# A change to a kernel

A Trainium2 kernel in raw Bass. Each change is traced through the code before it is run; then its result is given, and at the end why.

## The inputs

From the reference program:

~~~python
kernel_name = 'mk_decoder_preln_d1_seqx_r4_06ee3f'
~~~

The reference program's inputs, by name, type and shape:

~~~text
x: float32 [2, 1024, 256]
ctx_1024: float32 [2, 77, 256]
mask_BxS2_ik0: int32 [2, 77]
L0_attn_W_in: float32 [256, 4096]
L0_attn_b_in: float32 [4096]
L0_attn_W_out: float32 [1024, 256]
L0_attn_b_out: float32 [256]
L0_xattn_Wq: float32 [256, 256]
L0_xattn_bq: float32 [256]
L0_xattn_Wk: float32 [256, 256]
L0_xattn_bk: float32 [256]
L0_xattn_Wv: float32 [256, 256]
L0_xattn_bv: float32 [256]
L0_xattn_Wo: float32 [256, 256]
L0_xattn_bo: float32 [256]
L0_ffn_gate_w: float32 [8, 256]
L0_ffn_rms_w: float32 [256]
L0_ffn_W1: float32 [8, 704, 256]
L0_ffn_W2: float32 [8, 704, 256]
L0_ffn_W3: float32 [8, 256, 704]
~~~

## The kernel

This version passes the check below. Parts that the changes do not touch are left out, as marked.

~~~python
from contextlib import ExitStack
import concourse.bass as bass
from concourse import mybir
ALU = mybir.AluOpType
ACT = mybir.ActivationFunctionType
AX = mybir.AxisListType
F32 = mybir.dt.float32
F32R = mybir.dt.float32r
BF16 = mybir.dt.bfloat16
U32 = mybir.dt.uint32
P = 128
B, T, D = 2, 1024, 256
H, DH = 16, 64
DC = D // P
NT = B * T // P
SB = T // P
HALF = T // 2
PAIRS = B * H // 2
QP = H // 2
NB = 2 * SB
# ... lines 21 to 27 stand in the diff
XH, XD = 16, D // 16
KC = 77
HPB = 4
HPC = XH // DC
XK = XH * KC
XCH = -(-XK // P)
XROWS = tuple(min(P, XK - P * j) for j in range(XCH))
HEAD0 = tuple(P * j // KC for j in range(XCH))
HEADS = tuple((P * j + XROWS[j] - 1) // KC - HEAD0[j] + 1 for j in range(XCH))
XSLOT = tuple(sum(HEADS[:j]) for j in range(XCH + 1))
# ... lines 38 to 42 left out
ET = 2 * NT + E
# ... lines 44 to 78 left out
def program(nc, x, ctx_t, mask, w_in, b_in, w_out, w_x, b_cols, rows_in, gate_w, w1, w2, w3, consts, r_consts, out):
    with ExitStack() as ctx:
        def sb(name, shape, dt=F32):
            return ctx.enter_context(nc.sbuf_tensor(name, shape, dt))
# ... lines 83 to 86 left out
        ps_s = psum("ps_s", [P, 2, T])
        ps_o = psum("ps_o", [P, T])
        ps_p = psum("ps_p", [P, T])
        h_t = nc.dram_tensor("h_t", [PAIRS, P, T], F32, kind="Internal").ap()
# ... lines 91 to 93 left out
        xn_hi = sb("xn_hi", [P, DC, B * T], F32R)
        xn_lo = sb("xn_lo", [P, DC, B * T], F32R)
# ... lines 96 to 106 left out
        head_rows = sb("head_rows", [P, 2, T])
        qk, g_r = head_rows[:, 0], head_rows[:, 1]
        qk_sq = sb("qk_sq", [P, T])
        k_sq = sb("k_sq", [P, T])
        q_hi = sb("q_hi", [P, T], F32R)
        k_hi = sb("k_hi", [P, T], F32R)
        q_lo = sb("q_lo", [P, T], F32R)
        k_lo = sb("k_lo", [P, T], F32R)
        k_step = sb("k_step", [P, T])
        k2 = sb("k2", [P, NB])
        norms = sb("norms", [P, T])
# ... lines 118 to 128 stand in the diff
        eps_ln = sb("eps_ln", [P, 1])
        w_x_sb = sb("w_x_sb", [P, 4, DC, D])
        ctx3 = norms[:, 0:DC * B * 3 * KC].rearrange("p (c b k) -> p c b k", c=DC, b=B)
        b_qk_x = sb("b_qk_x", [P, 2 * DC])
        brow = sb("brow", [P, 4, D])
        mask_i = sb("mask_i", [P, B * KC], mybir.dt.int32)
        mask_f = sb("mask_f", [P, B, KC])
# ... lines 136 to 155 left out
        o_t = qk_sq[:, 0:D].rearrange("p (c t) -> p c t", t=P)
        xin = qk_sq[:, D:2 * D]
        sq_junk = qk_sq[:, 2 * D:3 * D]
        y_n = qk_sq[:, 3 * D:4 * D]
# ... lines 160 to 216 left out
        past = take(ET * (E - 1)).rearrange("p (i e) -> p i e", e=E - 1)
        tab_f = take(2 * ET + 10)
        base = take(NT * E).rearrange("p (n e) -> p n e", e=E)
        pick = take(NT * E).rearrange("p (n e) -> p n e", e=E)
        slot_f = take(2 * NT)
        hl_f = take(4 * NT)
        assert room_at[0] <= tile_at + H // 2 * D
# ... lines 224 to 230 stand in the diff
        tok_put = sb("tok_put", [P, 2], U32)
        pairs_i = sb("pairs_i", [P, 1], mybir.dt.int32)
        tab_i = sb("tab_i", [P, 2 * ET + 10], mybir.dt.int32)
        slot_i = sb("slot_i", [P, 2 * NT], U32)
        hl_i = sb("hl_i", [P, 4 * NT], U32)
        tok_i = sb("tok_i", [P, ET], U32)
        tok_now = sb("tok_now", [P, 2], U32)
        names = ("x_in", "xb_in", "cst_in", "c_in", "fill_s", "fill_ok", "xnb_ok", "max8_ok", "at_ok", "stats_ok", "aggr_ok", "std_ok", "rstd_ok", "xn_ok", "tr_ok", "xnt_ok",
                 "qk_in", "vg_in", "wqk_ok", "wvg_ok", "xh_ok", "x2_in", "q_proj", "k_proj", "v_proj", "g_proj", "k2_mm",
                 "v_turned", "s_ready", "av_blk", "sum_mm", "q_ok", "k_cp", "vt_ok", "g_ok", "hi_ok", "split_ok", "step_ok", "k2_ok",
                 "v_ok", "max_ok", "h_ok", "sqq_ok", "sqk_ok", "add0_ok", "add_ok", "addb_ok", "gr_ok", "sqrt_ok", "ln_ok", "w_ok", "rln_ok", "r_ok", "h_out",
                 "eps_ok", "oraw_ok", "wo_in", "bp_ok",
# ... lines 243 to 252 left out
        S_ = type("Sems", (), s)
# ... lines 254 to 258 left out
        def _(sp):
            sp.dma_start(x_first[0], x[0].rearrange("(n p) d -> p n d", p=P)).then_inc(S_.x_in, 16)
            sp.dma_start(cst[:], consts).then_inc(S_.cst_in, 16)
            def load_weights(p, q, kind, raw, landed, split):
                if not (isinstance(p, int) and p == 0):
                    sp.wait_ge(S_.x_in, 16)
                    sp.wait_ge(split, 2 * p)
                src = w_in.rearrange("(c p) (q h k n) -> p c q h k n", p=P, h=2, k=2, n=P)
                for c in range(DC):
                    sp.dma_start(raw[:, c], src[:, c, bass.ds(q, 1), :, kind, :].rearrange(
                        "p q h n -> p (q h) n")).then_inc(landed, 16)
            def load_qk(p, q):
                load_weights(p, q, 0, raw_qk, S_.qk_in, S_.wqk_ok)
            def load_vg(p, q):
                load_weights(p, q, 1, raw_vg, S_.vg_in, S_.wvg_ok)
# ... lines 274 to 280 stand in the diff
                    src = b_in[k // 2, (k % 2) * DH:(k % 2 + 1) * DH]
                    sp.dma_start(b_all[h * DH:(h + 1) * DH, k], src).then_inc(S_.cst_in, 16)
            sp.dma_start(x_first[1], x[1].rearrange("(n p) d -> p n d", p=P)).then_inc(S_.xb_in, 16)
            load_vg(0, 0)
            sp.wait_ge(S_.zero_ok, 1)
            sp.dma_start(y_rows[NT * P:], zeros).then_inc(S_.zero_out, 16)
            sp.dma_start(acc[NT * P:], zeros).then_inc(S_.zero_out, 16)
            load_qk(1, 1)
# ... lines 289 to 301 left out
            with sp.Fori(1, QP - 4) as p:
# ... lines 303 to 308 left out
            with sp.Fori(QP - 3, PAIRS - 4) as p:
# ... lines 310 to 332 left out
            def tile_rows(i):
                src = h_t.rearrange("(b q) p t -> b p q t", b=B)[bass.ds((i >> 3) & 1, 1), :, :, bass.ds((i & 7) * P, P)]
                return src.rearrange("b p q t -> p (b q) t")
            def load_tile(src, par):
                sp.dma_start(h_tile[:, par], src).then_inc((S_.ht_in, S_.ht_odd)[par], 16)
            def store_rows(i):
                sp.wait_ge(S_.x_in, 16)
                sp.wait_ge(S_.y_ok, i + 1)
                sp.dma_start(y_rows[bass.ds(i * P, P)], y_n).then_inc(S_.yr_out, 16)
                sp.wait_ge(S_.x_in, 16)
                sp.wait_ge(S_.base_ok, i + 1)
                base_rows = x_sb[:, bass.ds(i, 1), :].rearrange("p a d -> p (a d)")
                sp.dma_start(acc[bass.ds(i * P, P)], base_rows).then_inc(S_.ab_out, 16)
            def load_expert(e, slot):
                for k, w in enumerate((w1, w2)):
                    sp.dma_start(w12[:, slot, k], w[bass.ds(e, 1)].rearrange("e (c p) n -> p (e c) n", p=P)).then_inc(S_.e_in, 16)
                sp.dma_start(w3_sb[:, slot, 0:NC - 1], w3[bass.ds(e, 1), 0:(NC - 1) * P].rearrange(
                    "e (n p) d -> p (e n) d", p=P)).then_inc(S_.e_in, 16)
                sp.dma_start(w3_sb[0:DE - (NC - 1) * P, slot, NC - 1], w3[bass.ds(e, 1), (NC - 1) * P:DE].rearrange(
# ... lines 352 to 354 left out
            sp.wait_ge(S_.h_out, 16 * PAIRS // B)
# ... lines 356 to 362 left out
            sp.wait_ge(S_.h_out, 16 * PAIRS)
# ... lines 364 to 372 left out
            with sp.Fori(1, E // 2) as e2:
                for slot in range(2):
                    used = sp.value_load(tab_i[0:1, bass.ds(2 * ET + 2 * e2 + slot - 1, 1)], min_val=1, max_val=ET)
# ... lines 376 to 386 left out
        def _(pe):
            def turn_rows(k):
# ... lines 389 to 392 left out
                else:
# ... lines 394 to 397 left out
                    dst = ps_o[:, (k % 2) * HALF:(k % 2 + 1) * HALF]
# ... lines 399 to 420 left out
            def project_step(out, hi, lo, p, k, i):
                th, n, c = i // (3 * DC), i // DC % 3, i % DC
                w, xn_part = ((hi, xn_hi), (lo, xn_hi), (hi, xn_lo))[n]
                tok = ((p >> 3) & 1) * T + th * HALF
                return pe.matmul(out[:, th * HALF:(th + 1) * HALF], w[:, c, k, :], xn_part[:, c, bass.ds(tok, HALF)],
                                 start=n == c == 0, stop=n == 2 and c == DC - 1)
            STEPS = 2 * 3 * DC
            def project_qk(p, i0, i1, rows_before):
                for i in range(i0, i1):
                    if i == 0:
                        pe.wait_ge(S_.wqk_ok, 2 * p + 2)
                        if isinstance(p, int) and p == 1:
# ... lines 433 to 450 left out
            def norm_k(n, out):
                pe.wait_ge(S_.sqk_ok, n + 1)
                if not (isinstance(n, int) and n == 0):
                    pe.wait_ge(S_.max_ok, NB * n - 1)
                for b in range(SB):
                    mm = pe.matmul(out[:, 2 * b:2 * b + 2], k_sq[:, b * P:(b + 1) * P], cst[:, C_SK:C_SK + 2], start=True, stop=True)
                mm.then_inc(S_.k2_mm, 1)
            def project_v(n, keys):
                pe.wait_ge(S_.wvg_ok, 2 * n + 2)
                if keys is not None:
                    pe.wait_ge(S_.step_ok, keys)
                else:
                    pe.wait_ge(S_.q_ok, 1)
                for i in range(STEPS):
                    mm = project_step(ps_p, wvg_hi, wvg_lo, n, 0, i)
                mm.then_inc(S_.v_proj, 1)
            def project_g(n, out, keys=None):
                if keys is not None:
                    pe.wait_ge(S_.step_ok, keys)
                else:
                    pe.wait_ge(S_.max_ok, NB * n + NB)
                for i in range(STEPS):
                    mm = project_step(out, wvg_hi, wvg_lo, n, 1, i)
                mm.then_inc(S_.g_proj, 1)
            def turn_v(n):
                pe.wait_ge(S_.vt_ok, n + 1)
                if isinstance(n, int) and n == 0:
                    pe.wait_ge(S_.k2_ok, 1)
                else:
                    pe.wait_ge(S_.oraw_ok, n)
                for b in range(SB):
                    mm = pe.transpose(ps_o[:, b * P:(b + 1) * P], v_t[:, b * P:(b + 1) * P], ident)
                mm.then_inc(S_.v_turned, 1)
            def distances(n, b):
                fill = isinstance(n, int) and n == 0
# ... lines 486 to 511 left out
            def values(n, b):
# ... lines 513 to 516 left out
                for th in range(2):
                    t = slice(th * HALF, (th + 1) * HALF)
                    for h in range(2):
                        r = slice(h * DH, (h + 1) * DH)
                        mm = pe.matmul(ps_o[r, t], v_pair[:, b, r], wts[:, h, b, t], start=b == 0, stop=b == SB - 1)
# ... lines 522 to 534 left out
            def pair(p, first=False, ahead=2):
                if ahead == 0:
                    context()
                for b in range(SB):
                    values(p, b)
                    if ahead == 2:
                        project_qk(p + 2, QK_STEPS[b], QK_STEPS[b + 1], None if first else p)
                    if ahead >= 1:
                        distances(p + 1, b)
                if ahead >= 1:
                    if ahead == 1:
                        pe.wait_ge(S_.rln_ok, p)
                    project_v(p + 1, p + 3 if ahead == 2 else PAIRS)
                    project_g(p + 1, ps_s[:, 1])
                    turn_v(p + 1)
                row_sums(p, ahead >= 1)
                if ahead == 2:
                    norm_k(p + 2, ps_s[:, 0])
# ... lines 553 to 557 left out
            norm_k(0, ps_o)
# ... lines 559 to 572 left out
            pair(0, first=True)
            with pe.Fori(1, PAIRS - 2) as p:
                pair(p)
            pair(PAIRS - 2, ahead=1)
            pair(PAIRS - 1, ahead=0)
            bank_a, bank_b, bank_x = ps_o[:, 0:512], ps_o[:, 512:1024], ps_s[:, 1, 512:1024]
            def attn_out(i, par, q0, q1, n):
                if q0 == 0:
                    if n == 0:
                        pe.wait_ge(S_.oraw_ok, PAIRS)
# ... lines 583 to 606 left out
            def logits(i, n, m0, m1):
# ... lines 608 to 613 left out
                for m, (bank, at, h, heads) in enumerate(LOGITS[m0:m1], m0):
                    c, h0 = h // HPC, h % HPC
                    rhs = k_blk[:, bass.ds(((i >> 3) & 1) * DC + c, 1), h0:h0 + heads, :].rearrange("p a h k -> p (a h k)")
# ... lines 617 to 632 left out
            def x_values(i, e0, e1, n):
                if e0 == 0 and n >= 1:
                    pe.wait_ge(S_.x2_ok, i)
                for j in range(e0, e1):
# ... lines 637 to 643 left out
                    mm = pe.matmul(bank_x[:, HEAD0[j] * w:(HEAD0[j] + HEADS[j]) * w], p_t[0:XROWS[j], j, :],
                                   v_flat[0:XROWS[j], bass.ds((i >> 3) & 1, 1), XSLOT[j] * w:XSLOT[j + 1] * w],
# ... lines 646 to 713 left out
            with pe.Fori(2, NT // 2) as k:
# ... lines 715 to 733 left out
            def turn_in(i, par, k):
                pe.wait_ge((S_.yg_even, S_.yg_odd)[par], 16 * (k + 1))
                if not (isinstance(i, int) and i == 0):
                    pe.wait_ge(S_.ytt_ok, 2 * i)
                for c in range(DC):
                    mm = pe.transpose(ps_o[:, c * P:(c + 1) * P], y_in[:, par, c * P:(c + 1) * P], ident)
# ... lines 740 to 765 left out
            def down(i, par, slot, lead):
# ... lines 767 to 770 left out
                for n in range(NC):
                    m = min(P, DE - n * P)
                    mm = pe.matmul(ps_o[:, HALF:HALF + D], h_tt[0:m, par, n], w3_sb[0:m, bass.ds(slot, 1), n],
                                   start=n == 0, stop=n == NC - 1)
                mm.then_inc(S_.w3_mm, 1)
            def slot_of(i):
                return pe.value_load(tab_i[0:1, bass.ds(ET + i, 1)], min_val=0, max_val=1)
            def expert_tile(i, par, k, n, last=False):
                count = pe.value_load(tab_i[0:1, bass.ds(i, 1)], min_val=64, max_val=64 * E)
# ... lines 780 to 798 left out
            for k in range(2):
                pe.wait_ge(S_.ohw_ok, k + 1)
                for n in range(NT):
                    mm = pe.matmul(ps_o[:, 256:256 + 3 * ET], oh_lo[k][:, n], oh_w[k][:, :, n],
                                   start=k == n == 0, stop=k == 1 and n == NT - 1)
            mm.then_inc(S_.wslot_mm, 1)
            with pe.Fori(1, pairs - 1) as k:
# ... lines 806 to 812 left out
        def _(dve):
# ... lines 814 to 831 left out
            def turned_low(k):
                n, c = k // DC, k % DC
                src = ps_s[:, k // 2, (k % 2) * HALF:(k % 2 + 1) * HALF] if n < 2 else ps_o[:, (k % 2) * HALF:(k % 2 + 1) * HALF]
                dve.wait_ge(S_.xh_ok, k + 1)
                dve.tensor_tensor(xn_lo[:, c, n * HALF:(n + 1) * HALF], src, xn_hi[:, c, n * HALF:(n + 1) * HALF].bitcast(F32),
                                  ALU.subtract).then_inc(S_.xnt_ok, 1)
# ... lines 838 to 841 left out
            for i in range(SB):
                bn = dve.tensor_scalar(xn[0][:, i, :], x_first[0][:, i, :], mean_var[:, i, 0:1], rstd[:, i:i + 1],
                                       ALU.subtract, ALU.mult)
# ... lines 845 to 853 left out
            def bias(k, p):
                return b_pair[:, k, bass.ds(p & (QP - 1), 1)]
            def copy_q(n):
                dve.wait_ge(S_.q_proj, n + 1)
                if not (isinstance(n, int) and n == 0):
                    dve.wait_ge(S_.sqq_ok, n)
                dve.tensor_scalar(q32[:], ps_p[:], bias(0, n), -2.0, ALU.add, ALU.mult).then_inc(S_.q_ok, 1)
            def copy_k(n):
                dve.wait_ge(S_.k_proj, n + 1)
                if not (isinstance(n, int) and n == 0):
                    dve.wait_ge(S_.sqk_ok, n)
                src = ps_s[:, 1] if isinstance(n, int) and n == 0 else ps_p[:]
                dve.tensor_scalar(k32[:], src, bias(1, n), None, ALU.add).then_inc(S_.k_cp, 1)
                dve.tensor_scalar(k_step[:, 0:P], src[:, 0:P], bias(1, n), None, ALU.add)
                dve.wait_ge(S_.k_cp, n + 1)
                dve.scalar_tensor_tensor(out=k_step[:, P:], in0=src[:, P:], scalar=bias(1, n), in1=k32[:, 0:T - P],
                                         op0=ALU.add, op1=ALU.subtract).then_inc(S_.step_ok, 1)
            def split_high(n):
                dve.wait_ge(S_.q_ok, n + 1)
                dve.wait_ge(S_.step_ok, n + 1)
                dve.tensor_copy(q_hi[:], q32[:])
                dve.tensor_copy(k_hi[:], k_step[:]).then_inc(S_.hi_ok, 1)
            def split_low(n):
                dve.wait_ge(S_.hi_ok, n + 1)
                dve.tensor_tensor(q_lo[:], q32[:], q_hi[:].bitcast(F32), ALU.subtract)
                dve.tensor_tensor(k_lo[:], k_step[:], k_hi[:].bitcast(F32), ALU.subtract).then_inc(S_.split_ok, 1)
            def copy_k2(n):
                dve.wait_ge(S_.k2_mm, n + 1)
                dve.tensor_copy(k2[:], ps_o[:, 0:NB] if isinstance(n, int) and n == 0 else ps_s[:, 0, 0:NB]).then_inc(S_.k2_ok, 1)
            def copy_vt(n):
                dve.wait_ge(S_.v_proj, n + 1)
                dve.tensor_scalar(v_t[:], ps_p[:], bias(2, n), None, ALU.add).then_inc(S_.vt_ok, 1)
            def copy_g(n):
                dve.wait_ge(S_.g_proj, n + 1)
                g = vg[:, bass.ds(n & 1, 1)].rearrange("p a t -> p (a t)")
                dve.tensor_scalar(g, ps_p[:] if isinstance(n, int) and n == 0 else ps_s[:, 1], bias(3, n), None, ALU.add).then_inc(S_.g_ok, 1)
            def copy_v(n):
                dve.wait_ge(S_.v_turned, n + 1)
# ... lines 892 to 900 stand in the diff
                    dve.wait_ge(S_.sum_mm, n)
                for h in range(2):
                    dve.tensor_tensor(acc_w[:, h], wts[:, h, 0], wts[:, h, 1], ALU.add).then_inc(S_.add0_ok, 1)
            def add_second(n, b):
                dve.wait_ge(S_.w_ok, len(LOGS) * n + parts_until(LOGS, b))
                if b == 2:
                    dve.wait_ge(S_.add0_ok, 2 * n + 2)
                else:
                    dve.wait_ge(S_.addb_ok, NA * n + b - 2)
                dve.tensor_tensor(acc_w[:, 1], acc_w[:, 1], wts[:, 1, b], ALU.add).then_inc(S_.addb_ok, 1)
            def guard(n, b, free):
                if not (isinstance(n, int) and n == 0) and b <= 1:
# ... lines 913 to 918 left out
                for h in range(2):
                    dve.tensor_scalar(wts[:, h, b, :], ps_s[:, h, :], k2[:, 2 * b + h:2 * b + h + 1], 0.0,
                                      ALU.add, ALU.max).then_inc(S_.max_ok, 1)
            def guard_halves(b):
                for th in range(2):
                    t = slice(th * HALF, (th + 1) * HALF)
                    dve.wait_ge(S_.fill_s, 2 * b + th + 1)
                    for h in range(2):
                        g = dve.tensor_scalar(wts[:, h, b, t], ps_s[:, h, t], k2[:, 2 * b + h:2 * b + h + 1], 0.0, ALU.add, ALU.max)
                        if th:
                            g.then_inc(S_.max_ok, 1)
                        elif h:
                            g.then_inc(S_.fill_ok, 1)
            def gate(n):
# ... lines 933 to 939 stand in the diff
                dve.wait_ge(S_.kv_mm, 1)
                for b in range(B):
                    for c in range(DC):
                        kk = dve.tensor_scalar(k_raw[:, b * DC + c], ps_s[:, 0, (b * DC + c) * KC:(b * DC + c + 1) * KC],
                                               b_qk_x[:, DC + c:DC + c + 1], None, ALU.add)
                kk.then_inc(S_.k_ok, 1)
                dve.wait_ge(S_.k_ok, 1)
                for bc in range(B * DC):
                    dve.tensor_tensor(k_blk[:, bc], k_raw[:, bc].unsqueeze(1).broadcast_to([P, HPC, KC]),
                                      cst[:, C_HM:C_HM + HPC].unsqueeze(2).broadcast_to([P, HPC, KC]), ALU.mult)
                dve.wait_ge(S_.wqk_ok, 2 * PAIRS)
                dve.wait_ge(S_.wvg_ok, 2 * PAIRS)
                for b in range(B):
                    for j in range(XCH):
                        rows, h0, h1 = XROWS[j], HEAD0[j], HEAD0[j] + HEADS[j]
                        src = ps_s[0:rows, 1, b * HALF + XSLOT[j] * XD:b * HALF + XSLOT[j + 1] * XD]
                        vv = dve.tensor_tensor(v_blk[0:rows, b, XSLOT[j]:XSLOT[j + 1], 0:XD], src.rearrange("p (h d) -> p h d", d=XD),
                                               brow[0:rows, 1, h0 * XD:h1 * XD].rearrange("p (h d) -> p h d", d=XD), ALU.add)
# ... lines 958 to 960 left out
                for b in range(B):
                    for j in range(XCH):
                        rows, at = XROWS[j], slice(XSLOT[j], XSLOT[j + 1])
                        dve.tensor_copy(v_blk[0:rows, b, at, XD:XD + 1], member[0:rows, at])
                        vv = dve.tensor_tensor(v_blk[0:rows, b, at, 0:XD], v_blk[0:rows, b, at, 0:XD],
                                               member[0:rows, at].broadcast_to([rows, HEADS[j], XD]), ALU.mult)
                vv.then_inc(S_.kv_ok, 1)
            def pair(p, first=False, ahead=2):
                if ahead >= 1:
                    dve.wait_ge(S_.k2_ok, p + 2)
                add_first(p)
                if ahead == 0:
                    context()
# ... lines 974 to 980 stand in the diff
                    if 1 <= b < SB - 1:
                        add_second(p, b + 1)
                    if ahead >= 1:
                        guard(p + 1, b, NA * p + (b - 1) if b >= 2 else None)
                copy_values(p)
                if ahead == 2:
                    split_high(p + 2)
                if ahead >= 1:
                    copy_vt(p + 1)
                    copy_g(p + 1)
                    copy_v(p + 1)
# ... lines 992 to 997 stand in the diff
            copy_k(0)
            row_rstd(1)
            split_low(0)
            copy_k2(0)
            copy_vt(0)
            for b in range(SB):
                if b == 4:
                    dve.wait_ge(S_.zero_out, 32)
                guard_halves(b)
                if b == 0:
                    copy_v(0)
                if b == 3:
                    copy_q(1)
                    turned_low(4)
                    turned_low(5)
                if b == 4:
                    turned_low(6)
                    turned_low(7)
            copy_k(1)
            split_high(1)
            copy_g(0)
# ... lines 1019 to 1025 stand in the diff
            dve.wait_ge(S_.x2_in, 16)
            dve.tensor_tensor(x_sb, x_sb, brow[:, 0:1].broadcast_to([P, NT, D]), ALU.add).then_inc(S_.xb_ok, 1)
            bank_a, bank_b, bank_x = ps_o[:, 0:512], ps_o[:, 512:1024], ps_s[:, 1, 512:1024]
            def xt(i):
                return x_sb[:, bass.ds(i, 1), :].rearrange("p a d -> p (a d)")
            def residual(i, n):
                dve.wait_ge(S_.y_mm, i + 1)
                if n == 0:
# ... lines 1034 to 1036 left out
                dve.tensor_tensor(x1s, xt(i), bank_a[:, 0:D], ALU.add).then_inc(S_.x1_ok, 1)
# ... lines 1038 to 1044 left out
            def norm_x(i, n):
# ... lines 1046 to 1049 left out
                dve.tensor_scalar(xn2, x1s, mv2[:, 0, 0:1], r2[:, 0:1], ALU.subtract, ALU.mult).then_inc(S_.xn2_ok, 1)
# ... lines 1051 to 1053 left out
            def copy_xq(i):
                dve.wait_ge(S_.q_mm, i + 1)
                for c in range(DC):
                    q = dve.tensor_scalar(q_t[:, c], bank_b[:, c * P:(c + 1) * P], b_qk_x[:, c:c + 1], XD ** -0.5, ALU.add, ALU.mult)
                q.then_inc(S_.qt_ok, 1)
            def mask_max(i, n):
                m = mask_f[:, bass.ds((i >> 3) & 1, 1), :]
                def mask(r):
# ... lines 1062 to 1066 left out
                    dve.tensor_tensor(lg[:, h:h + heads, :],
                                      ps_s[:, bank // 2, at:at + heads * KC].rearrange("p (h k) -> p h k", k=KC),
                                      m.broadcast_to([P, heads, KC]), ALU.add).then_inc(S_.l_ok, 1)
# ... lines 1070 to 1086 left out
            def divide(i):
# ... lines 1088 to 1091 left out
                dve.tensor_tensor(o_x, av[:, :, 0:XD], den[:].unsqueeze(2).broadcast_to([P, XH, XD]), ALU.mult).then_inc(S_.o_ok, 1)
# ... lines 1093 to 1095 left out
            def residual2(i, n):
# ... lines 1097 to 1100 left out
                dve.tensor_tensor(x2s, xt(i), bank_x[:, 0:D], ALU.add).then_inc(S_.x2_ok, 1)
# ... lines 1102 to 1107 left out
            def norm_x2(i, n):
# ... lines 1109 to 1111 left out
                dve.tensor_scalar(xin, x2s, mv2[:, 1, 0:1], r2[:, 1:2], ALU.subtract, ALU.mult).then_inc(S_.xin_ok, 1)
            def expert_in(i, n):
# ... lines 1114 to 1116 left out
                dve.scalar_tensor_tensor(out=y_n, in0=xin, scalar=r2[:, 2:3], in1=brow[:, 3], op0=ALU.mult,
                                         op1=ALU.mult).then_inc(S_.y_ok, 1)
# ... lines 1119 to 1124 left out
            def best_two(i):
                dve.wait_ge(S_.gl_ok, i + 1)
                dve.tensor_copy(gl[:, bass.ds(i, 1), :].rearrange("p a e -> p (a e)"), g_now[:])
                dve.max(v_now[:], g_now[:]).then_inc(S_.max8_ok, 1)
                dve.wait_ge(S_.max8_ok, i + 1)
                dve.tensor_copy(top[:, bass.ds(i, 1), :].rearrange("p a e -> p (a e)"), v_now[:]).then_inc(S_.top_ok, 1)
                dve.max_index(at_now[:], v_now[:], g_now[:]).then_inc(S_.at_ok, 1)
                dve.wait_ge(S_.at_ok, i + 1)
                dve.tensor_copy(top_f[:, bass.ds(i, 1), :].rearrange("p a e -> p (a e)"), at_now[:, 0:2]).then_inc(S_.topf_ok, 1)
# ... lines 1134 to 1164 left out
            for t in range(4):
                step(t, t, s2=t >= 1, s3=t >= 2, s4=t >= 3, s5=False)
                if t == 0:
                    gate(PAIRS - 1)
                    dve.wait_ge(S_.h_ok, PAIRS)
            with dve.Fori(4, NT) as t:
# ... lines 1171 to 1179 left out
            dve.tensor_tensor(pw[:, 0], top[:, :, 1], top[:, :, 0], ALU.subtract).then_inc(S_.dlt_ok, 1)
# ... lines 1181 to 1186 left out
            dve.tensor_tensor(a17[:, 0:NT], w_full[:, 0], w_full[:, 1], ALU.add).then_inc(S_.a_ok, 1)
            dve.wait_ge(S_.pe_ok, 1)
            dve.tensor_scalar(pw[:, 2], pw[:, 1], 1.0, None, ALU.add).then_inc(S_.pw_ok, 1)
# ... lines 1190 to 1192 left out
            dve.tensor_tensor(pw[:, 4], pw[:, 3], pw[:, 1], ALU.mult).then_inc(S_.pw_ok, 1)
# ... lines 1194 to 1198 left out
            dve.tensor_reduce(nt_e, over, AX.X, ALU.add).then_inc(S_.rt_ok, 1)
            dve.wait_ge(S_.rt_ok, 2)
            dve.tensor_tensor(ex_t, nt_e.unsqueeze(1).broadcast_to([P, 9, E]),
                              rc[:, R_EXCL:R_EXCL + 9 * E].rearrange("p (k e) -> p k e", e=E), ALU.mult).then_inc(S_.rt_ok, 1)
            dve.wait_ge(S_.rt_ok, 3)
            dve.tensor_reduce(starts, ex_t, AX.X, ALU.add).then_inc(S_.rt_ok, 1)
            dve.wait_ge(S_.rt_ok, 4)
            dve.tensor_scalar(st128, starts[:, 0:E], float(P), None, ALU.mult).then_inc(S_.rt_ok, 1)
# ... lines 1207 to 1209 left out
            dve.tensor_tensor(base, ps_s[:, 0, 0:NT * E].rearrange("p (n e) -> p n e", e=E),
                              st128.unsqueeze(1).broadcast_to([P, NT, E]), ALU.add).then_inc(S_.rt_ok, 1)
            dve.wait_ge(S_.rt_ok, 7)
            dve.tensor_reduce(tab_f[:, 0:ET], past, AX.X, ALU.add).then_inc(S_.rt_ok, 1)
            dve.tensor_tensor(pick, w_full[:, 0], base, ALU.mult).then_inc(S_.rt_ok, 1)
            dve.wait_ge(S_.rt_ok, 9)
            dve.tensor_scalar(tab_f[:, 0:ET], tab_f[:, 0:ET], 1.0, 64.0, ALU.add, ALU.mult)
            dve.tensor_tensor(past, past, rc[:, R_SIGN:R_SIGN + E - 1].unsqueeze(1).broadcast_to([P, ET, E - 1]), ALU.mult)
            dve.tensor_reduce(slot_f[:, 0:NT], pick, AX.X, ALU.add).then_inc(S_.rt_ok, 1)
            dve.wait_ge(S_.rt_ok, 10)
            dve.tensor_reduce(tab_f[:, ET:2 * ET], past, AX.X, ALU.add)
            dve.tensor_copy(tab_f[:, 2 * ET:2 * ET + 9], starts)
            dve.tensor_scalar(tab_f[:, 2 * ET + 9:], starts[:, E:E + 1], -3.0, None, ALU.add)
            dve.tensor_tensor(pick, w_full[:, 1], base, ALU.mult).then_inc(S_.rt_ok, 1)
            dve.wait_ge(S_.rt_ok, 11)
            dve.tensor_reduce(slot_f[:, NT:], pick, AX.X, ALU.add).then_inc(S_.rt_ok, 1)
# ... lines 1226 to 1243 left out
            for k in range(2):
                dve.tensor_tensor(oh_hi[k][:, :, 1], oh_hi[k][:, :, 0],
                                  rc[:, R_TOK:R_TOK + NT].unsqueeze(2).broadcast_to([P, NT, ET]), ALU.mult)
                q = dve.tensor_scalar(oh_hi[k][:, :, 0], oh_hi[k][:, :, 0], rc[:, R_LANE:R_LANE + 1], None, ALU.mult)
            q.then_inc(S_.oh2_ok, 1)
            dve.wait_ge(S_.tok_mm, 1)
            dve.tensor_scalar(tab_f[:, 0:ET], ps_s[:, 0, 512 + ET:512 + 2 * ET], float(P), -1.0, ALU.mult, ALU.add)
            dve.tensor_scalar(tab_f[:, ET:2 * ET], ps_s[:, 0, 512:512 + ET], 0.0, rc[:, R_PAD:R_PAD + 1],
                              ALU.is_equal, ALU.mult).then_inc(S_.tok_ok, 1)
            dve.wait_ge(S_.tok_ok, 1)
            dve.tensor_tensor(tab_f[:, 0:ET], tab_f[:, 0:ET], tab_f[:, ET:2 * ET], ALU.add).then_inc(S_.tok_ok, 1)
            dve.wait_ge(S_.tok_ok, 2)
            dve.tensor_tensor(tok_i[:], tab_f[:, 0:ET], ps_s[:, 0, 512:512 + ET], ALU.add).then_inc(S_.tok_ok, 1)
# ... lines 1257 to 1260 left out
            dve.tensor_tensor(w_rest[:, 0], w_all, w_parts[:, 0], ALU.subtract).then_inc(S_.wp_ok, 1)
# ... lines 1262 to 1264 left out
            dve.tensor_tensor(w_parts[:, 2], w_rest[:, 0], w_parts[:, 1], ALU.subtract).then_inc(S_.wp_ok, 1)
            def weigh_slots(k):
                dve.wait_ge(S_.hl_ok, 2)
                one_hot = oh_w[k][:, 0]
# ... lines 1269 to 1272 left out
                for j in (1, 2):
                    q = dve.tensor_tensor(oh_w[k][:, j], one_hot,
                                          w_parts[:, j, k * NT:(k + 1) * NT].unsqueeze(2).broadcast_to([P, NT, ET]), ALU.mult)
                q.then_inc(S_.wp_ok, 1)
                dve.wait_ge(S_.wp_ok, 6 + 2 * k)
                dve.tensor_tensor(one_hot, one_hot, w_parts[:, 0, k * NT:(k + 1) * NT].unsqueeze(2).broadcast_to([P, NT, ET]),
                                  ALU.mult).then_inc(S_.ohw_ok, 1)
            def read_slot_weights():
                part = ps_o[:, 256:256 + 3 * ET].rearrange("p (j e) -> p j e", j=3)
                dve.wait_ge(S_.wslot_mm, 1)
                dve.tensor_copy(w_slot[:], part[:, 0]).then_inc(S_.wslot_ok, 1)
                for j in (1, 2):
                    dve.wait_ge(S_.wslot_ok, j)
                    dve.tensor_tensor(w_slot[:], w_slot[:], part[:, j], ALU.add).then_inc(S_.wslot_ok, 1)
            def copy_in(i, par, n):
# ... lines 1288 to 1291 left out
                dve.tensor_copy(hi, ps_o[:, 0:D]).then_inc(S_.ytt_ok, 1)
                dve.wait_ge(S_.ytt_ok, 2 * i + 1)
                dve.tensor_tensor(lo, ps_o[:, 0:D], hi.bitcast(F32), ALU.subtract).then_inc(S_.ytt_ok, 1)
            def low_parts(i, par, slot, first, last):
                for kc in range(first, last):
                    dve.wait_ge(S_.whi_ok, 2 * DC * i + kc + 1)
                    for a, b, hi, lo in pieces(W_HI[par][kc], W_LO[par][kc]):
                        raw_part = w12[:, bass.ds(slot, 1), kc // DC, kc % DC, a:b].rearrange("p s n -> p (s n)")
                        low = dve.tensor_tensor(lo, raw_part, hi.bitcast(F32), ALU.subtract)
                    low.then_inc(S_.wlo_ok, 1)
            def slot_of(i):
                return dve.value_load(tab_i[0:1, bass.ds(ET + i, 1)], min_val=0, max_val=1)
            def gated(i, par, j, n):
# ... lines 1305 to 1308 left out
                dve.tensor_tensor(h_sb[:, par, t], s_up[:, t], ps_s[:, 1, j * HALF:j * HALF + DEH], ALU.mult).then_inc(S_.hm_ok, 1)
# ... lines 1310 to 1340 left out
            with dve.Fori(2, pairs - 1) as k:
# ... lines 1342 to 1347 left out
        def _(act):
            act.wait_ge(S_.eps_ok, 1)
            def row_std(b):
                act.wait_ge(S_.aggr_ok, b + 1)
                act.activation(std[:, b * SB:(b + 1) * SB], mean_var[:, b * SB:(b + 1) * SB, 1], ACT.Sqrt,
                               bias=eps_ln[:, 0:1]).then_inc(S_.std_ok, 1)
            def turned_high(k):
                n, c = k // DC, k % DC
                src = ps_s[:, k // 2, (k % 2) * HALF:(k % 2 + 1) * HALF] if n < 2 else ps_o[:, (k % 2) * HALF:(k % 2 + 1) * HALF]
                act.wait_ge(S_.tr_ok, k + 1)
                act.activation(xn_hi[:, c, n * HALF:(n + 1) * HALF], src, ACT.Copy).then_inc(S_.xh_ok, 1)
# ... lines 1359 to 1365 left out
            act.wait_ge(S_.step_ok, 1)
            act.activation(k_hi[:], k_step[:], ACT.Copy).then_inc(S_.hi_ok, 1)
            def chunk(start, end):
                return wts[:, :, start:end, :].rearrange("p h b t -> p h (b t)")
            def rows_log(n):
                act.wait_ge(S_.sum_mm, n + 1)
                if not (isinstance(n, int) and n == 0):
                    act.wait_ge(S_.gr_ok, n)
                act.activation(rinv[:], ps_p[:], ACT.Ln, bias=eps_d[:, 0:1]).then_inc(S_.rln_ok, 1)
# ... lines 1375 to 1377 left out
            def roots(n):
                for start, end in ROOTS:
                    if isinstance(n, int) and start in (2, 4):
                        turned_high(start + 2)
                        turned_high(start + 3)
                    act.wait_ge(S_.max_ok, NB * n + 2 * end)
                    act.activation(chunk(start, end), chunk(start, end), ACT.Sqrt).then_inc(S_.sqrt_ok, 1)
            def weights(n, first):
                act.preload_act_table_set("natural_log_exp_and_others")
                for c, (start, end) in enumerate(LOGS):
                    act.wait_ge(S_.sqrt_ok, len(ROOTS) * n + parts_until(ROOTS, end - 1))
# ... lines 1389 to 1395 stand in the diff
            roots(0)
            weights(0, True)
            with act.Fori(1, PAIRS) as p:
                roots(p)
                weights(p, False)
            rows_log(PAIRS - 1)
            rows_inverse(PAIRS - 1)
# ... lines 1403 to 1409 left out
            def rstd_of(i, src, dst, scale, eps, logged, ready):
                act.activation(dst, src, ACT.Ln, bias=eps[:, 0:1], scale=scale).then_inc(logged, 1)
# ... lines 1412 to 1442 left out
            with act.Fori(4, NT) as t:
# ... lines 1444 to 1459 left out
            def copy_out(i, par, k, n):
# ... lines 1461 to 1464 left out
                act.activation(o_sb[:, par], ps_o[:, HALF:HALF + D], ACT.Copy, scale=w_slot[:, bass.ds(i, 1)]).then_inc(S_.o_ok2, 1)
            def slot_and_count(i):
                return (act.value_load(tab_i[0:1, bass.ds(ET + i, 1)], min_val=0, max_val=1),
                        act.value_load(tab_i[0:1, bass.ds(i, 1)], min_val=64, max_val=64 * E))
            def high_parts(i, par, slot, count, first, last):
                if first == 0:
                    act.wait_ge(S_.e_in, count)
                    if not (isinstance(i, int) and i <= 1):
                        act.wait_ge(S_.ug_mm, 2 * i - 2)
                for kc in range(first, last):
                    for a, b, hi in W_HI[par][kc]:
                        raw_part = w12[:, bass.ds(slot, 1), kc // DC, kc % DC, a:b].rearrange("p s n -> p (s n)")
# ... lines 1477 to 1498 left out
            with act.Fori(2, pairs - 1) as k:
# ... lines 1500 to 1506 left out
        def _(pool):
            unit = cst[:, C_UNIT:C_UNIT + 1].broadcast_to([P, T])
            def split_w(n, raw, hi, lo, landed, done, projected, width):
                pool.wait_ge(landed, 16 * DC * (n + 1))
                if not (isinstance(n, int) and n == 0):
                    pool.wait_ge(projected, n)
                out_hi, out_lo = (w[:].rearrange("p c k (h d) -> p c h k d", d=DH) for w in (hi, lo))
                src = raw[:].rearrange("p c h (k d) -> p c h k d", d=DH)
                one = unit[:, 0:2 * P].rearrange("p (h k d) -> p h k d", k=2, d=DH)
                for c in range(DC):
                    w = pool.tensor_tensor(out_hi[:, c], src[:, c], one, ALU.mult)
                w.then_inc(done, 1)
                pool.wait_ge(done, 2 * n + 1)
                for c in range(DC):
                    w = pool.tensor_tensor(out_lo[:, c], src[:, c], out_hi[:, c].bitcast(F32), ALU.subtract)
# ... lines 1522 to 1526 left out
            def square_q(n, turned):
# ... lines 1528 to 1530 left out
                pool.tensor_tensor(q_sq(n)[:], q32[:], q32[:], ALU.mult).then_inc(S_.sqq_ok, 1)
            def square_k(n):
                pool.wait_ge(S_.k_cp, n + 1)
                if not (isinstance(n, int) and n == 0):
                    pool.wait_ge(S_.k2_mm, n)
                pool.tensor_tensor(k_sq[:], k32[:], k32[:], ALU.mult).then_inc(S_.sqk_ok, 1)
            def add_block(n, b):
# ... lines 1538 to 1543 left out
                pool.tensor_tensor(acc_w[:, 0], acc_w[:, 0], wts[:, 0, b], ALU.add).then_inc(S_.add_ok, 1)
            def gate_rows(n):
                pool.wait_ge(S_.r_ok, n + 1)
                g = vg[:, bass.ds(n & 1, 1)].rearrange("p a t -> p (a t)")
                pool.wait_ge(S_.g_ok, n + 1)
                pool.tensor_tensor(g, g, rinv[:], ALU.mult).then_inc(S_.gr_ok, 1)
            def pair(p, first=False, ahead=2, later=3):
                for b in range(2, SB):
                    if b == 4 and not first:
                        gate_rows(p - 1)
                    add_block(p, b)
                if ahead == 2:
                    square_k(p + 2)
                    square_q(p + 2, p + 2)
                    if later == 3:
                        split_qk(p + 3)
                    split_vg(p + 2)
# ... lines 1561 to 1567 left out
            for i in range(SB):
                bn = pool.tensor_scalar(xn[1][:, i, :], x_first[1][:, i, :], mean_var[:, SB + i, 0:1], rstd[:, SB + i:SB + i + 1],
                                        ALU.subtract, ALU.mult)
# ... lines 1571 to 1575 left out
            pair(0, first=True)
            with pool.Fori(1, PAIRS - 3) as p:
                pair(p)
            pair(PAIRS - 3, later=2)
            pair(PAIRS - 2, ahead=1)
            pair(PAIRS - 1, ahead=0)
# ... lines 1582 to 1584 left out
            def step(t, s1=True, s2=True, s4=True):
                if s4:
                    i = t - 3
                    x2 = x_sb[:, bass.ds(i, 1), :].rearrange("p a d -> p (a d)")
                    pool.wait_ge(S_.xin_ok, i + 1)
                    pool.tensor_tensor(x2, x2s, xin, ALU.add).then_inc(S_.base_ok, 1)
                if s2:
                    for r, (_, h, heads) in enumerate(LBANKS):
                        pool.wait_ge(S_.lmax_ok, 3 * t + r - 2)
                        pool.tensor_tensor(lg[:, h:h + heads, :], lg[:, h:h + heads, :],
                                           lmax[:, h:h + heads].unsqueeze(2).broadcast_to([P, heads, KC]), ALU.subtract).then_inc(S_.sub_ok, 1)
                if s1:
                    x1 = x_sb[:, bass.ds(t, 1), :].rearrange("p a d -> p (a d)")
                    pool.wait_ge(S_.xn2_ok, t + 1)
                    pool.tensor_tensor(x1, x1s, brow[:, 2], ALU.add).then_inc(S_.x1b_ok, 1)
            for t in range(4):
                step(t, s2=t >= 1, s4=t >= 3)
            with pool.Fori(4, NT) as t:
# ... lines 1603 to 1605 left out
            def fetch(k, par, n):
# ... lines 1607 to 1613 left out
                pool.tensor_copy(tok_now[:, par:par + 1], tok_i[:, bass.ds(i, 1)]).then_inc(now, 1)
                pool.wait_ge(S_.slot_ok, 1)
                pool.wait_ge(now, k if n else par + 1)
                pool.indirect_dma_start(out=y_in[:, par], out_offset=None, in_=y_rows,
                                        in_offset=bass.IndirectOffsetOnAxis(ap=tok_now[:, par:par + 1], axis=0)).then_inc(q, 16)
            def put(k, par, first=False):
                i = 2 * k + par
                now = S_.put_first if first else (S_.put_even, S_.put_odd)[par]
# ... lines 1622 to 1624 left out
                if not first:
# ... lines 1626 to 1628 left out
                pool.tensor_copy(tok_put[:, par:par + 1], tok_i[:, bass.ds(i, 1)]).then_inc(now, 1)
                pool.wait_ge(S_.slot_ok, 1)
                pool.wait_ge(now, par + 1 if first else k)
                pool.indirect_dma_start(out=acc, out_offset=bass.IndirectOffsetOnAxis(ap=tok_put[:, par:par + 1], axis=0),
                                        in_=o_sb[:, par], in_offset=None,
                                        compute_op=ALU.add).then_inc((S_.os_even, S_.os_odd)[par], 16)
# ... lines 1635 to 1648 left out
            with pool.Fori(3, pairs) as k:
# ... lines 1650 to 1656 left out
def kernel(x, ctx_1024, mask_BxS2_ik0, L0_attn_W_in, L0_attn_b_in, L0_attn_W_out, L0_attn_b_out,
# ... lines 1658 to 1663 left out
    laid_out = {
# ... lines 1665 to 1670 left out
        "w_x": np.stack([a(w).T for w in (L0_xattn_Wq, L0_xattn_Wk, L0_xattn_Wv, L0_xattn_Wo)]),
        "b_cols": np.concatenate([a(b).reshape(DC, P).T for b in (L0_xattn_bq, L0_xattn_bk)], axis=1),
        "rows_in": np.stack([a(b) for b in (L0_attn_b_out, L0_xattn_bv, L0_xattn_bo, L0_ffn_rms_w)]),
        "gate_w": a(L0_ffn_gate_w).T,
# ... lines 1675 to 1683 left out
    out = nc.dram_tensor("out_y", (B, T, D), F32, kind="ExternalOutput").ap()
# ... lines 1685 to 1687 left out
~~~

## The check

Each version is built for the chip and then run in the instruction-level simulator with its race detector on. The run must end, and the outputs must be finite and agree with the reference within bounds. A version can fail by a data race, a semaphore race, a deadlock, NaN or inf, wrong values, a read of memory that it has not written, or a refusal by the build. The simulator fills memory that was never written with NaN and refuses most reads of bytes that still belong to an earlier tile. The race detector takes semaphore waits and drains, with what follows from them, as order. Queue order serves between TensorE's matmuls and transposes, except in the row-tile case below; on another engine it does not order a compute instruction's write after an earlier compute instruction's read, whatever the distance. It also counts as data races, when nothing orders them, two engines on one PSUM bank and 32-partition quadrant, reads included; two matmuls from different row tiles of one tiling mode into one bank and quadrant; and two Pool instructions in which different Q7 cores both read or both write the same 16 partitions, the cores being counted from each operand's start partition. A wait on an engine's compute instruction covers its earlier compute instructions. Most reads of SBUF or PSUM bytes last written under another tensor's name are refused, padding included.

## Change 1, to the kernel above

~~~diff
--- before.py
+++ after.py
@@ -21,7 +21,7 @@
 NA = (SB - 2)
 ROOTS = ((0, 2), (2, 4), (4, 6), (6, 7), (7, 8))
 LOGS = ((0, 1), (1, 2), (2, 3), (3, 4), (4, 6), (6, 8))
-QK_STEPS = (0, 0, 4, 8, 12, 15, 18, 22, 24)
+QK_STEPS = (0, 0, 5, 9, 12, 18, 20, 23, 24)
 def parts_until(parts, block):
     return next(i + 1 for i, (_, end) in enumerate(parts) if block < end)
 EPS_D, EPS_LN, EPS_RMS = 1e-4, 1e-5, 1e-6
@@ -118,11 +118,13 @@
         vg = sb("vg", [P, 2, T])
         v_aug = sb("v_aug", [P, 2, SB, P])
         wts = sb("wts", [P, 2, SB, T])
-        o_raw = sb("o_raw", [P, T])
+        o_raws = sb("o_raws", [P, 2, T])
         rinv = sb("rinv", [P, T])
         q32, k32, v_t = qk, norms, qk_sq
+        def o_raw(n):
+            return o_raws[:, bass.ds(n & 1, 1)].rearrange("p a t -> p (a t)")
         def q_sq(n):
-            return o_raw if isinstance(n, int) and n == 0 else qk_sq
+            return o_raws[:, 1] if isinstance(n, int) and n == 0 else qk_sq
         acc_w = v_aug[:].rearrange("p a b t -> p a (b t)")
         v_pair = g_r[:].rearrange("p (b d) -> p b d", d=P)
         eps_d = sb("eps_d", [P, 1])
@@ -224,7 +226,7 @@
         flat = (v_aug[:].rearrange("p a b t -> p (a b t)"), vg[:].rearrange("p a t -> p (a t)"))
         oh_lo = [v[:, 0:NT * P // 2].bitcast(BF16).rearrange("p (n s) -> p n s", s=P) for v in flat]
         oh_hi = [v[:, 0:NT * ET].bitcast(BF16).rearrange("p (n j e) -> p n j e", j=2, e=ET) for v in (norms, qk)]
-        oh_w = [v[:, 0:3 * NT * ET // 2].bitcast(BF16).rearrange("p (j n e) -> p j n e", j=3, e=ET) for v in (o_raw, g_r)]
+        oh_w = [v[:, 0:3 * NT * ET // 2].bitcast(BF16).rearrange("p (j n e) -> p j n e", j=3, e=ET) for v in (o_raws[:, 0], g_r)]
         w_parts = sb("w_parts", [P, 3, 2 * NT], BF16)
         w_rest = sb("w_rest", [P, 2, 2 * NT])
         w_slot = sb("w_slot", [P, ET])
@@ -274,7 +276,7 @@
             def store_pair(p):
                 sp.wait_ge(S_.x_in, 16)
                 sp.wait_ge(S_.h_ok, p + 1)
-                sp.dma_start(h_t[bass.ds(p, 1)].rearrange("a p t -> p (a t)"), o_raw[:]).then_inc(S_.h_out, 16)
+                sp.dma_start(h_t[bass.ds(p, 1)].rearrange("a p t -> p (a t)"), o_raw(p)).then_inc(S_.h_out, 16)
             load_qk(0, 0)
             for k in range(4):
                 for h in range(2):
@@ -892,9 +894,9 @@
                 dve.tensor_copy(v_pair.rearrange("p b d -> p (b d)"), ps_o[:]).then_inc(S_.v_ok, 1)
             def copy_values(n):
                 dve.wait_ge(S_.av_blk, SB * (n + 1))
-                if not (isinstance(n, int) and n == 0):
-                    dve.wait_ge(S_.h_out, 16 * n)
-                dve.tensor_copy(o_raw[:], ps_o[:]).then_inc(S_.oraw_ok, 1)
+                if not (isinstance(n, int) and n <= 1):
+                    dve.wait_ge(S_.h_out, 16 * (n - 1))
+                dve.tensor_copy(o_raw(n), ps_o[:]).then_inc(S_.oraw_ok, 1)
             def add_first(n):
                 dve.wait_ge(S_.w_ok, len(LOGS) * n + parts_until(LOGS, 1))
                 if not (isinstance(n, int) and n == 0):
@@ -933,7 +935,7 @@
                 dve.wait_ge(S_.gr_ok, n + 1)
                 dve.wait_ge(S_.oraw_ok, n + 1)
                 g = vg[:, bass.ds(n & 1, 1)].rearrange("p a t -> p (a t)")
-                dve.tensor_tensor(o_raw[:], o_raw[:], g, ALU.mult).then_inc(S_.h_ok, 1)
+                dve.tensor_tensor(o_raw(n), o_raw(n), g, ALU.mult).then_inc(S_.h_ok, 1)
             def context():
                 dve.wait_ge(S_.c_in, C_IN)
                 dve.tensor_scalar(mask_f[:].rearrange("p b k -> p (b k)"), mask_i[:], NEG, None, ALU.mult)
@@ -974,7 +976,7 @@
                 for b in range(SB):
                     if b == 3 and ahead == 2:
                         copy_q(p + 2)
-                    if b == 5 and not first:
+                    if b == 5 and ahead == 0:
                         gate(p - 1)
                     if b == 7 and ahead == 2:
                         copy_k(p + 2)
@@ -992,6 +994,8 @@
                 if ahead == 2:
                     split_low(p + 2)
                     copy_k2(p + 2)
+                if ahead >= 1 and not first:
+                    gate(p - 1)
             row_stats(1)
             copy_q(0)
             row_aggr(1)
@@ -1019,7 +1023,8 @@
             split_low(1)
             copy_k2(1)
             pair(0, first=True)
-            with dve.Fori(1, PAIRS - 2) as p:
+            pair(1)
+            with dve.Fori(2, PAIRS - 2) as p:
                 pair(p)
             pair(PAIRS - 2, ahead=1)
             pair(PAIRS - 1, ahead=0)
@@ -1389,7 +1394,7 @@
                     act.activation(chunk(start, end), chunk(start, end), ACT.Ln, bias=eps_d[:, 0:1]).then_inc(S_.ln_ok, 1)
                     act.wait_ge(S_.ln_ok, len(LOGS) * n + c + 1)
                     act.activation(chunk(start, end), chunk(start, end), ACT.Exp, scale=-2.0).then_inc(S_.w_ok, 1)
-                    if c == 1 and not first:
+                    if c == 2 and not first:
                         rows_log(n - 1)
                     if c == 3 and not first:
                         rows_inverse(n - 1)
~~~

### Trace

1. Hunks in order.
 - QK_STEPS: PE slices of `project_qk` over b.
 - `o_raws [P, 2, T]` replaces `o_raw [P, T]`; `o_raw(n)` picks slot n & 1; `q_sq(0)` becomes slot 1.
 - `oh_w[0]` uses slot 0.
 - `store_pair` reads `o_raw(p)`.
 - `copy_values` writes `o_raw(n)` and waits `h_out` for 16 * (n - 1), with none for n <= 1.
 - `gate` works on `o_raw(n)`, still with `vg[n & 1]`.
 - DVE `pair`: gate at b == 5 only when ahead == 0; otherwise `gate(p - 1)` stands at the end, after `copy_k2`.
 - Pair 1 is peeled from the DVE loop, which starts at 2.
 - ACT: `rows_log(n - 1)` moves from c == 1 to c == 2.

2. QK_STEPS. There are 24 steps, 12 for q and 12 for k. The new slices per b are 0, 5, 4, 3, 6, 2, 3, 1. Q still ends with b = 3 and k with b = 7, where DVE calls `copy_q(p + 2)` and `copy_k(p + 2)`. The start of k stays at b = 4. The conditions inside `project_qk` are partly left out, but they depend on i, and i = 0 still falls in b = 1. No cyclic wait appears in the printed lines.

3. rows_log. Could the later place close a cycle with PE? In `weights(p)`, chunk c = 2 needs `sqrt_ok` of pair p. That needs `max_ok` from `guard(p, b)`, which runs in DVE pair p - 1. Nothing from PE pair p is needed, so a PE wait on `rln_ok` p is met. `rows_inverse` stays at c == 3, after the Ln. Pool's `gate_rows(p - 1)` at b == 4 still gets `r_ok` p. That closes.

4. Space and shapes. The growth is 1024 * 4 = 4096 bytes per partition. Several allocations are left out, so the total cannot be formed. `o_raw(n)` is a [P, T] view made like the one for `vg`, legal on DVE, Pool and DMA. In `copy_values` for n = 0 and 1 the slice is static; inside Fori it is a register value, as for `vg`.

5. First trips of the slots. Slot 1 first holds `q_sq(0)`, written by Pool and read by PE for pair 0. `copy_values(1)` waits `av_blk` >= 16, PE work after those reads, and the wait covers earlier PE instructions. Slot 0 is written by `copy_values(0)` and read by `gate(0)` at the end of pair 1. `copy_values(2)` needs store 0 finished: `h_out` >= 16. `gate(1)` comes later, so store 1 is not issued yet and only store 0 can supply the count.

6. Middle trip, p = 5. `copy_values(5)` waits for 64, which is stores 0 to 3. `gate(3)` ended pair 4, and `gate(4)` comes after this copy. The count is unambiguous here.

7. Last trips; PAIRS = 16. Pair 14 ends with `gate(13)`, allowing store 13. Pair 15 has ahead = 0, so `gate(14)` runs at b == 5 and allows store 14 before `copy_values(15)`. That copy waits `h_out` >= 16 * 14 = 224. Stores 0 to 12 account for 208, so 8 increments from store 13 and 8 from store 14 would meet it. The Trainium skill's page on DMA warns of exactly this: two DMAs in flight on one semaphore, with each engine finishing on its own. Store 13 reads slot 1, which `copy_values(15)` overwrites. The printed `store_pair` waits only on `x_in` and `h_ok`; the SP tail (lines 310 to 332) is left out. This is a probable semaphore race, met late.

8. The moved gate also reads vg. `gate(n)` reads `vg[:, bass.ds(n & 1, 1)]`. What writes that slot before the new place? In pair p the order is now `copy_values(p)`, `split_high(p + 2)`, `copy_vt(p + 1)`, `copy_g(p + 1)`, `copy_v(p + 1)`, `split_low`, `copy_k2`, `gate(p - 1)`. `copy_g(p + 1)` writes slot (p + 1) & 1, the same as (p - 1) & 1. For p = 1, `copy_g(2)` fills vg[0], and then `gate(0)` reads vg[0]. The value is g of pair 2, without pair 0's rinv factor. The old gate at b == 5 read the slot before `copy_g`. So every gate placed at the end multiplies by the wrong g.

9. Is Pool's in-place `gate_rows(p - 1)` also unordered with `copy_g(p + 1)`? `guard(p + 1, b, NA * p + (b - 1))` passes a count that fits `add_ok`; its wait lines are left out. Were it so, the guard at b = 7 would cover Pool's `add_block(p, 7)`, and `gate_rows` at b == 4 with it. This pair is not needed for the verdict.

10. Is the read in `gate` ordered after the write in `copy_g`? Both are on DVE. The skill's VectorE page says the pipeline flush does not make a same-engine read-after-write safe, and the check takes waits and drains as order. `gate(n)` waits `gr_ok` n + 1 and `oraw_ok` n + 1, neither produced after `copy_g(n + 2)`. Nothing on DVE waits `g_ok` between them in the printed lines.

11. An indirect path must be tested. For middle pairs `copy_k2(p + 2)` waits `k2_mm`, behind PE's `row_sums`, whose waits are left out. Pair 14 has no such detour: with ahead = 1 the tail is `copy_vt(15)`, `copy_g(15)`, `copy_v(15)`, `gate(13)`. `copy_v(15)` waits `v_turned` >= 16. PE's `turn_v(15)` waits `vt_ok` >= 16, from before `copy_g(15)`, and `oraw_ok` >= 15, earlier still. `gate(13)` waits `gr_ok` >= 14 and `oraw_ok` >= 14; `gr_ok` 14 comes from Pool's `gate_rows(13)`, which waits `g_ok` >= 14, i.e. `copy_g(13)`. None covers `copy_g(15)`, whose `g_ok` count is 16. So the write of vg[1] by `copy_g(15)` and its read by `gate(13)` are unordered. The same most likely holds from pair 1 on.

12. Weighing. The gate and `copy_g` touch the same vg slot with no wait between them: a data race, certain in pair 14 and probably first met in pair 1. Without the detector, the same fault gives finite wrong values through pairs 0 to 13. The shared `h_out` count at pair 15 comes later. The forecast is a failure reported as a data race on vg, with wrong values next in likelihood.

Verdict before the run: it fails with a data race (chance of passing: 3 in 100).

### Result

The version failed with a data race.

~~~text
RaceCondition: Single-core race (core 0)
READ(vg) without proper synchronization with prior op WRITE(vg) which is DVE instruction #178, but this READ is only synchronized with DVE instructions through #177.
Prior Instruction I-3564 : DVE TensorScalarPtr wait:S[g_proj]>=3 out=[dt.float32@vg_set:[[2048, 128], [1, 1024]]] in=[dt.float32@ps_s_set+1024:[[2048, 128], [1, 1024]], dt.float32@b_pair_set+26:[[32, 128], [1, 1]]] op0=AluOpType.add reverse0=False op1=AluOpType.bypass reverse1=False apply_transpose=False is_tensor_scalar_addr=False is_scalar_tensor_tensor=False is_tensor_tensor_scan=False negate_second_output=False  update:S[g_ok]++1
Current Instruction I-3574 : DVE TensorTensor wait:S[oraw_ok]>=1 out=[dt.float32@o_raws_set:[[2048, 128], [1, 1024]]] in=[dt.float32@o_raws_set:[[2048, 128], [1, 1024]], dt.float32@vg_set:[[2048, 128], [1, 1024]]] op=AluOpType.mult  update:S[h_ok]++1
~~~

## Trying a fix

Steps 8, 10 and 11 found it: I-3564 is `copy_g(2)`, waiting `g_proj` 3; I-3574 is `gate(0)`, waiting `oraw_ok` 1, and both use `vg` slot 0. The gate must precede `copy_g`, with a wait on `h_ok` between them for the write after the read. Step 7's 224, which may be ambiguous, becomes 240 in pair 15.

~~~diff
--- before.py
+++ after.py
@@ -896,5 +896,6 @@
                 dve.wait_ge(S_.av_blk, SB * (n + 1))
                 if not (isinstance(n, int) and n <= 1):
-                    dve.wait_ge(S_.h_out, 16 * (n - 1))
+                    stored = n if isinstance(n, int) and n == PAIRS - 1 else n - 1
+                    dve.wait_ge(S_.h_out, 16 * stored)
                 dve.tensor_copy(o_raw(n), ps_o[:]).then_inc(S_.oraw_ok, 1)
             def add_first(n):
@@ -990,4 +991,7 @@
                 if ahead >= 1:
                     copy_vt(p + 1)
+                    if not first:
+                        gate(p - 1)
+                        dve.wait_ge(S_.h_ok, p)
                     copy_g(p + 1)
                     copy_v(p + 1)
@@ -995,6 +999,4 @@
                     split_low(p + 2)
                     copy_k2(p + 2)
-                if ahead >= 1 and not first:
-                    gate(p - 1)
             row_stats(1)
             copy_q(0)
~~~

`gate(p - 1)` now reads g of its own pair, and `h_ok` at p orders `copy_g(p + 1)` after it. Its `gr_ok` needs nothing from DVE's tail, so no cycle shows. `copy_values(15)` counts all 15 stores that can be in flight; `gate(14)` at b == 5 supplies the last. No memory is added. The risks are left-out SP lines and left-out waits that relied on the earlier gate or the old QK_STEPS. A pass is more likely than not. Chance of passing: 77 in 100.

The patched version passed the check.

The pass bears out that reading g before `copy_g(p + 1)`, with the `h_ok` wait between, cures the race; the patched version was not run on a chip. "all 15 stores that can be in flight" is false: `copy_values(14)` has waited for stores 0 to 12, so at most 13 and 14 can be. The gate is no longer last in the tail, and `copy_g` now waits behind it. The count of 240 was not tested alone.

## Why change 1 failed

The deciding rule comes from the Trainium skill's VectorE page and the message: queue order and the DRAIN do not make a same-engine read-after-write safe. The slot arithmetic comes from the code.

Before the change the read was protected by at least two paths. `project_g(p + 1, ...)` waits `max_ok` through the guard of b = 7, which DVE runs after the gate of b = 5, and `copy_g(p + 1)` waits `g_proj`. Also, `copy_values(p)` waited `h_out` >= 16 * p, which needs the store after `gate(p - 1)`. With the gate after the guards and the smaller count, neither path covers it, so the patched version needs its own wait for the write after the read.

A chip would be harmed: even in perfect order, `gate(0)` would multiply by pair 2's g without pair 0's rinv (not run). A wait alone at the late gate would only silence the race detector's report on `vg`.

The trace in hindsight. Steps 8, 10 and 11 decided it. The trace proved pair 14 and called pair 1 likely; the message settles pair 1.

Step 9 rested on left-out guard waits, and step 2 partly on left-out PE lines. Step 7's count recounts as 16 * 14 = 224, of which stores 0 to 12 give 208. Whether 8 + 8 from stores 13 and 14 could supply the rest stays open, since the SP tail is left out and no run showed it. The kernel before the change leaves no such doubt: `copy_values(15)` waits for 240, all of stores 0 to 14, and no later store is issued by then. The patched version restores that count for pair 15.

To carry over. When a consumer is moved later in a software-pipelined loop, check every operand it reads against the next write of its bytes, not only the one given a second slot. Here the producer two pairs ahead, `copy_g(p + 1)`, reused the slot of `gate(p - 1)`.
